# Two half-step mixture-of-experts attention blocks around a decayed retention layer

A Trainium2 kernel in raw Bass, and a series of changes to it. Each change is traced through the code, then its result is given.

The kernel runs `PHASES` = 8 phases of 32 units: four chunks of 512 tokens pass once through the first expert block and once through the second, with retention on a chunk after its first pass. In each unit tensor forms one 128-row slice of an expert's hidden layer (`up`) and, three units later, its share of the down projection (`down`), with weights and activations split into a rounded high part and a low remainder. Scalar applies the relu, the high splits of the weights and half of those of the hidden layer, vector does the other high splits, the low splits, gating and normalisation, and gpsimd adds expert outputs into `facc` and forms the weight remainders. While phase j runs its experts, attention, softmax and gates for phase j + 1 and the fold and retention of phase j - 1 are interleaved at fixed unit numbers. Every queue runs in its own program order, and counting semaphores alone order the queues against each other.

## The inputs

The reference program's inputs, by name, type and shape:

~~~text
L0_attn_x: float32 [8, 256, 128]
L0_attn_decay_logit: float32 []
L0_attn_out_scale: float32 []
L0_attn_q_scale: float32 [128]
L0_attn_k_scale: float32 [128]
L0_ffn_Wq: float32 [128, 128]
L0_ffn_bq: float32 [128]
L0_ffn_Wk: float32 [128, 128]
L0_ffn_bk: float32 [128]
L0_ffn_Wv: float32 [128, 128]
L0_ffn_bv: float32 [128]
L0_ffn_Wo: float32 [128, 128]
L0_ffn_bo: float32 [128]
L0_ffn_Wg: float32 [128, 8]
L0_ffn_bg: float32 [8]
L0_ffn_W1: float32 [8, 128, 512]
L0_ffn_b1: float32 [8, 512]
L0_ffn_W2: float32 [8, 512, 128]
L0_ffn_b2: float32 [8, 128]
~~~

## The kernel

This version passes the check below.

~~~python
from contextlib import ExitStack
import concourse.bass as bass
from concourse import mybir
F32 = mybir.dt.float32
F32R = mybir.dt.float32r
ALU = mybir.AluOpType
ACT = mybir.ActivationFunctionType
AX_X = mybir.AxisListType.X
P = 128
NCH = 4
CH = 512
TL = CH // P
SEQ = 256
NB = CH // SEQ
NE = 8
DQ = 4
UNITS = NE * DQ
PHASES = 2 * NCH
EPS = 1e-5
LAG = 3
NU = 2
NWR = 4
NHF = 4
NHS = 4
ROW_B1, ROW_B2 = 0, 32
ROW_BQ, ROW_BK, ROW_BV, ROW_BO, ROW_QS, ROW_KS = range(40, 46)
NROWS = 46
AT_NORM = 0
AT_UT, AT_Q, AT_K = 5, 7, 8
AT_SC = (9, 10)
AT_AT = (13, 15)
AT_C, AT_A, AT_LG, AT_GT = 17, 19, 22, 26
AT_FOLD = 7
AT_RNORM = 8
AT_VT = 12
AT_RSC = (14, 16)
AT_R = 19
HI_ON_ACT = [n % 2 == 0 for n in range(UNITS)]
def macaron(nc, x, decay_logit, out_scale, q_scale, k_scale, Wq, bq, Wk, bk, Wv, bv, Wo, bo,
            Wg, bg, W1, b1, W2, b2, shapes, gates_dram, out):
    ctx = ExitStack()
    with ctx:
        def sb(name, shape, dt=F32):
            return ctx.enter_context(nc.sbuf_tensor(name, shape, dt))
        def bank(name):
            return ctx.enter_context(nc.psum_tensor(name, [P, 512], F32))
        def sem(name):
            return ctx.enter_context(nc.semaphore(name))
        xs = sb("xs", [P, NCH * TL, P])
        w1raw = sb("w1raw", [P, NWR, CH])
        w2raw = sb("w2raw", [P, NWR, CH])
        w1hi = sb("w1hi", [P, NE, CH], F32R)
        w1lo = sb("w1lo", [P, NE, CH], F32R)
        w2hi = sb("w2hi", [P, NE, CH], F32R)
        w2lo = sb("w2lo", [P, NE, CH], F32R)
        wq = sb("wq", [P, P])
        wk = sb("wk", [P, P])
        wv = sb("wv", [P, P])
        wo = sb("wo", [P, P])
        wvT = sb("wvT", [P, P])
        wvo = sb("wvo", [P, P])
        bvo = sb("bvo", [P, 1])
        wg = sb("wg", [P, NE])
        bg_all = sb("bg_all", [P, NE])
        prow = sb("prow", [NROWS, P])
        pcol = sb("pcol", [P, NROWS])
        shp = sb("shp", [P, P + 2 * 384])
        ident = shp[:, 0:P]
        expo = shp[:, P:P + 384]
        causal = shp[:, P + 384:P + 768]
        dcy = sb("dcy", [P, 8])
        oscale = sb("oscale", [P, 1])
        dmask = sb("dmask", [P, 384])
        mhalf = sb("mhalf", [P, TL])
        u = sb("u", [P, TL, P])
        v = sb("v", [P, TL, P])
        st_p = sb("st_p", [P, TL, 6])
        mv_p = sb("mv_p", [P, TL, 2])
        rs_p = sb("rs_p", [P, 2, TL])
        st_r = sb("st_r", [P, TL, 6])
        mv_r = sb("mv_r", [P, TL, 2])
        rs_r = sb("rs_r", [P, 2, TL])
        uT = sb("uT", [P, CH])
        qT = sb("qT", [P, CH])
        kT = sb("kT", [P, CH])
        smx = sb("smx", [P, NB, 2])
        nmx = sb("nmx", [P, NB, 2])
        esum = sb("esum", [P, NB, 2])
        rsum = sb("rsum", [P, NB, 2])
        ex = sb("ex", [P, NB, 2, SEQ])
        attn = sb("attn", [P, NB, 2, SEQ])
        attnT = sb("attnT", [P, NB, 2, SEQ])
        cT = sb("cT", [P, CH])
        facc = sb("facc", [P, 2, CH])
        zhi = sb("zhi", [P, 2, CH], F32R)
        zlo = sb("zlo", [P, 2, CH], F32R)
        lg = sb("lg", [P, TL, NE])
        lmx = sb("lmx", [P, TL])
        lsh = sb("lsh", [P, TL, NE])
        lex = sb("lex", [P, TL, NE])
        lsm = sb("lsm", [P, TL])
        lrc = sb("lrc", [P, TL])
        gts = sb("gts", [P, TL, NE])
        gT = sb("gT", [NE, CH])
        gbc = sb("gbc", [P, 2, NE, CH])
        hF = sb("hF", [P, NHF, CH])
        hhi = sb("hhi", [P, NHS, CH], F32R)
        hlo = sb("hlo", [P, NHS, CH], F32R)
        gated = sb("gated", [P, 2, CH])
        rqT = sb("rqT", [P, CH])
        rkT = sb("rkT", [P, CH])
        pT = sb("pT", [P, NB, 384])
        up_ps = [bank(f"up_ps{i}") for i in range(NU)]
        down_ps = [bank(f"down_ps{i}") for i in range(2)]
        p_ps = [bank(f"p_ps{i}") for i in range(2)]
        r_ps = [bank(f"r_ps{i}") for i in range(2)]
        shapes_in = sem("shapes_in")
        x0_in = sem("x0_in")
        xrest_in = sem("xrest_in")
        prow_in = sem("prow_in")
        wattn_in = sem("wattn_in")
        bcast_in = sem("bcast_in")
        w1_in = [sem(f"w1_in{e}") for e in range(NE)]
        w2_in = [sem(f"w2_in{e}") for e in range(NE)]
        mhalf_set = sem("mhalf_set")
        whi_done = sem("whi_done")
        wlo_done = sem("wlo_done")
        pcolT_ready, pcol_done = sem("pcolT_ready"), sem("pcol_done")
        wvT_ready, wvT_done = sem("wvT_ready"), sem("wvT_done")
        wvo_ready, wvo_done = sem("wvo_ready"), sem("wvo_done")
        bvo_ready, bvo_done = sem("bvo_ready"), sem("bvo_done")
        dcy_vec, dcy_act, dmask_done = sem("dcy_vec"), sem("dcy_act"), sem("dmask_done")
        up_ready, relu_done = sem("up_ready"), sem("relu_done")
        hi_act_done, hi_vec_done, lo_done = sem("hi_act_done"), sem("hi_vec_done"), sem("lo_done")
        down_ready, gate_done, sum_done = sem("down_ready"), sem("gate_done"), sem("sum_done")
        p_stat, p_var, p_eps, p_rstd, p_u = (sem(f"p_{n}") for n in ("stat", "var", "eps", "rstd", "u"))
        r_stat, r_var, r_eps, r_rstd, r_v = (sem(f"r_{n}") for n in ("stat", "var", "eps", "rstd", "v"))
        uT_ready, uT_done = sem("uT_ready"), sem("uT_done")
        q_ready, q_done = sem("q_ready"), sem("q_done")
        k_ready, k_done = sem("k_ready"), sem("k_done")
        sc_ready, smx_done, nmx_done = sem("sc_ready"), sem("smx_done"), sem("nmx_done")
        exp_done, rsum_done, attn_done = sem("exp_done"), sem("rsum_done"), sem("attn_done")
        at_ready, at_done = sem("at_ready"), sem("at_done")
        c_ready, c_done = sem("c_ready"), sem("c_done")
        a_ready, z_done, zhi_done, zlo_done = sem("a_ready"), sem("z_done"), sem("zhi_done"), sem("zlo_done")
        lg_ready, lg_done, lmx_done, lsh_done = sem("lg_ready"), sem("lg_done"), sem("lmx_done"), sem("lsh_done")
        lex_done, lsm_done, lrc_done, gts_done = sem("lex_done"), sem("lsm_done"), sem("lrc_done"), sem("gts_done")
        gT_ready, gT_done = sem("gT_ready"), sem("gT_done")
        gates_out = sem("gates_out")
        gbc_in = [sem(f"gbc_in{i}") for i in range(2)]
        fold_ready, fold_done = sem("fold_ready"), sem("fold_done")
        vT_ready, rqk_done = sem("vT_ready"), sem("rqk_done")
        rsc_ready, pT_done = sem("rsc_ready"), sem("pT_done")
        r_ready, rx_done = sem("r_ready"), sem("rx_done")
        stored = sem("stored")
        per_phase = {True: HI_ON_ACT.count(True), False: HI_ON_ACT.count(False)}
        def hi_count(j, n, on_act):
            return per_phase[on_act] * j + HI_ON_ACT[:n + 1].count(on_act)
        def rows_of(chunk):
            return xs[:, bass.ds(chunk * TL, TL), :] if not isinstance(chunk, int) else \
                xs[:, chunk * TL:(chunk + 1) * TL, :]
        def row_tile(chunk, t):
            return xs[:, bass.ds(chunk * TL + t, 1), :] if not isinstance(chunk, int) else \
                xs[:, chunk * TL + t, :]
        def dram_rows(t, chunk0, n):
            return t.rearrange("b s h -> (b s) h").rearrange("(t p) h -> p t h", p=P)[
                :, chunk0 * TL:(chunk0 + n) * TL, :]
        block = ctx.enter_context(nc.Block())
        @block.sync
        def _(sp):
            sp.dma_start(rows_of(0), dram_rows(x, 0, 1)).then_inc(x0_in, 16)
            sp.dma_start(shp[:, :], shapes).then_inc(shapes_in, 16)
            for w, dst in ((Wq, wq), (Wk, wk), (Wv, wv), (Wo, wo), (Wg, wg)):
                sp.dma_start(dst[:, :], w).then_inc(wattn_in, 16)
            def load_expert(e):
                if e >= NWR:
                    sp.wait_ge(wlo_done, 2 * (e - NWR) + 1)
                sp.dma_start(w1raw[:, e % NWR, :], W1[e]).then_inc(w1_in[e], 16)
                if e >= NWR:
                    sp.wait_ge(wlo_done, 2 * (e - NWR) + 2)
                sp.dma_start(w2raw[:, e % NWR, :].rearrange("p (c h) -> p c h", c=DQ),
                             W2[e].rearrange("(c p) h -> p c h", p=P)).then_inc(w2_in[e], 16)
            def spread_gates(k):
                par = k % 2
                sp.wait_ge(gT_done, k + 1)
                if k >= 2:
                    sp.wait_ge(gbc_in[par], 16 * (k // 2))
                sp.dma_start(gates_dram[par], gT[:, :]).then_inc(gates_out, 16)
                sp.wait_ge(gates_out, 16 * (k + 1))
                if k >= 2:
                    sp.wait_ge(gate_done, NE * (k - 1))
                sp.dma_start(gbc[:, par, :, :], gates_dram[par:par + 1].to_broadcast([P, NE, CH])
                             ).then_inc(gbc_in[par], 16)
            def store(j):
                c = j % NCH
                sp.wait_ge(fold_done, j + 1)
                sp.dma_start(dram_rows(out, c, 1), rows_of(c)).then_inc(stored, 16)
            for e in range(NWR):
                load_expert(e)
            spread_gates(0)
            for e in range(NWR, NE):
                load_expert(e)
            for j in range(PHASES):
                if j > NCH:
                    store(j - 1)
                if j + 1 < PHASES:
                    spread_gates(j + 1)
            store(PHASES - 1)
            sp.wait_ge(stored, 16 * NCH)
        @block.tensor
        def _(pe):
            def up(j, n):
                e, d = divmod(n, DQ)
                T = UNITS * j + n
                if n == 0:
                    pe.wait_ge(zlo_done, j + 1)
                if j == 0 and d == 0:
                    pe.wait_ge(wlo_done, 2 * e + 1)
                if T >= NU:
                    pe.wait_ge(relu_done, T - NU + 1)
                dst = up_ps[n % NU][:, :]
                cols = slice(P * d, P * d + P)
                pe.matmul(dst, w1lo[:, e, cols], zhi[:, j % 2, :], start=True, stop=False)
                pe.matmul(dst, w1hi[:, e, cols], zlo[:, j % 2, :], start=False, stop=False)
                pe.matmul(dst, w1hi[:, e, cols], zhi[:, j % 2, :], start=False, stop=True).then_inc(up_ready, 1)
            def down(j, n):
                e, d = divmod(n, DQ)
                T = UNITS * j + n
                if j == 0 and d == 0:
                    pe.wait_ge(wlo_done, 2 * e + 2)
                G = NE * j + e
                if d == 0 and G >= 2:
                    pe.wait_ge(gate_done, G - 1)
                pe.wait_ge(lo_done, T + 1)
                dst = down_ps[e % 2][:, :]
                cols = slice(P * d, P * d + P)
                h = T % NHS
                pe.matmul(dst, w2lo[:, e, cols], hhi[:, h, :], start=(d == 0), stop=False)
                pe.matmul(dst, w2hi[:, e, cols], hlo[:, h, :], start=False, stop=False)
                pe.matmul(dst, w2hi[:, e, cols], hhi[:, h, :], start=False, stop=(d == DQ - 1)
                          ).then_inc(down_ready, 1)
            def transpose_tiles(dst, src_of, done):
                for t in range(TL):
                    last = pe.transpose(dst[:, t * P:(t + 1) * P], src_of(t), ident)
                last.then_inc(done, 1)
            def p_uT(k):
                pe.wait_ge(p_u, k + 1)
                if k >= 1:
                    pe.wait_ge(gT_done, k)
                transpose_tiles(p_ps[0], lambda t: u[:, t, :], uT_ready)
            def p_q(k):
                pe.wait_ge(uT_done, k + 1)
                pe.matmul(p_ps[1][:, :], wq[:, :], uT[:, :], start=True, stop=True).then_inc(q_ready, 1)
            def p_k(k):
                pe.wait_ge(uT_done, k + 1)
                pe.matmul(p_ps[0][:, :], wk[:, :], uT[:, :], start=True, stop=True).then_inc(k_ready, 1)
            def p_scores(k, b):
                pe.wait_ge(q_done, k + 1)
                pe.wait_ge(k_done, k + 1)
                keys = kT[:, b * SEQ:(b + 1) * SEQ]
                for i in range(2):
                    last = pe.matmul(p_ps[1 - b][:, i * SEQ:(i + 1) * SEQ],
                                     qT[:, b * SEQ + i * P:b * SEQ + (i + 1) * P], keys, start=True, stop=True)
                last.then_inc(sc_ready, 1)
            def p_attnT(k, b):
                pe.wait_ge(attn_done, NB * k + b + 1)
                for kt in range(2):
                    for i in range(2):
                        at = kt * SEQ + i * P
                        last = pe.transpose(p_ps[1 - b][:, at:at + P], attn[:, b, i, kt * P:(kt + 1) * P], ident)
                last.then_inc(at_ready, 1)
            def p_context(k):
                pe.wait_ge(at_done, NB * (k + 1))
                for b in range(NB):
                    for kt in range(2):
                        last = pe.matmul(p_ps[1][:, b * SEQ:(b + 1) * SEQ], u[:, 2 * b + kt, :],
                                         attnT[:, b, kt, :], start=(kt == 0), stop=(kt == 1))
                last.then_inc(c_ready, 1)
            def p_project(k):
                pe.wait_ge(c_done, k + 1)
                if k == 0:
                    pe.wait_ge(wvo_done, 1)
                pe.matmul(p_ps[0][:, :], wvo[:, :], cT[:, :], start=True, stop=True).then_inc(a_ready, 1)
            def p_logits(k):
                pe.wait_ge(z_done, k + 1)
                for t in range(TL):
                    last = pe.matmul(p_ps[1][:, t * NE:(t + 1) * NE], facc[:, k % 2, t * P:(t + 1) * P],
                                     wg[:, :], start=True, stop=True)
                last.then_inc(lg_ready, 1)
            def p_gatesT(k):
                pe.wait_ge(gts_done, k + 1)
                for t in range(TL):
                    last = pe.transpose(p_ps[0][0:NE, t * P:(t + 1) * P], gts[:, t, :], ident)
                last.then_inc(gT_ready, 1)
            def fold(j):
                pe.wait_ge(sum_done, NE * (j + 1))
                if 1 <= j <= NCH:
                    pe.wait_ge(rx_done, j)
                elif j > NCH:
                    pe.wait_ge(fold_done, j)
                transpose_tiles(r_ps[0], lambda t: facc[:, j % 2, t * P:(t + 1) * P], fold_ready)
            def r_vT(c):
                pe.wait_ge(r_v, c + 1)
                transpose_tiles(r_ps[1], lambda t: v[:, t, :], vT_ready)
            def r_scores(c, b):
                pe.wait_ge(rqk_done, c + 1)
                o = b * SEQ
                pe.matmul(r_ps[b][:, 0:P], rkT[:, o:o + P], rqT[:, o:o + P], start=True, stop=True)
                pe.matmul(r_ps[b][:, P:P + SEQ], rkT[:, o + P:o + SEQ], rqT[:, o:o + SEQ],
                          start=True, stop=True).then_inc(rsc_ready, 1)
            def r_retrieve(c):
                pe.wait_ge(pT_done, NB * (c + 1))
                for b in range(NB):
                    t0 = r_ps[0][:, (2 * b) * P:(2 * b + 1) * P]
                    t1 = r_ps[0][:, (2 * b + 1) * P:(2 * b + 2) * P]
                    pe.matmul(t0, pT[:, b, 0:P], v[:, 2 * b, :], start=True, stop=False)
                    pe.matmul(t0, pT[:, b, P:2 * P], v[:, 2 * b + 1, :], start=False, stop=True)
                    last = pe.matmul(t1, pT[:, b, 2 * P:3 * P], v[:, 2 * b + 1, :], start=True, stop=True)
                last.then_inc(r_ready, 1)
            pe.wait_ge(shapes_in, 16)
            p_uT(0)
            pe.wait_ge(wattn_in, 16 * 5)
            p_q(0)
            p_k(0)
            pe.wait_ge(prow_in, 16 * 8)
            pe.transpose(up_ps[0][:, 0:NROWS], prow[:, :], ident[0:NROWS, 0:NROWS]).then_inc(pcolT_ready, 1)
            pe.transpose(up_ps[1][:, 0:P], wv[:, :], ident).then_inc(wvT_ready, 1)
            pe.wait_ge(wvT_done, 1)
            pe.matmul(down_ps[0][:, 0:P], wvT[:, :], wo[:, :], start=True, stop=True).then_inc(wvo_ready, 1)
            pe.wait_ge(pcol_done, 1)
            pe.matmul(down_ps[1][:, 0:1], wo[:, :], pcol[:, ROW_BV:ROW_BV + 1], start=True, stop=True
                      ).then_inc(bvo_ready, 1)
            for b in range(NB):
                p_scores(0, b)
            for b in range(NB):
                p_attnT(0, b)
            p_context(0)
            p_project(0)
            p_logits(0)
            p_gatesT(0)
            pe.wait_ge(wvo_done, 1)
            pe.wait_ge(bvo_done, 1)
            for j in range(PHASES):
                for n in range(UNITS):
                    up(j, n)
                    if n >= LAG:
                        down(j, n - LAG)
                    elif j >= 1:
                        down(j - 1, UNITS + n - LAG)
                    if j >= 1:
                        if n == AT_FOLD:
                            fold(j - 1)
                        if j <= NCH:
                            if n == AT_VT:
                                r_vT(j - 1)
                            if n in AT_RSC:
                                r_scores(j - 1, AT_RSC.index(n))
                            if n == AT_R:
                                r_retrieve(j - 1)
                    k = j + 1
                    if k < PHASES:
                        if n == AT_UT:
                            p_uT(k)
                        if n == AT_Q:
                            p_q(k)
                        if n == AT_K:
                            p_k(k)
                        if n in AT_SC:
                            p_scores(k, AT_SC.index(n))
                        if n in AT_AT:
                            p_attnT(k, AT_AT.index(n))
                        if n == AT_C:
                            p_context(k)
                        if n == AT_A:
                            p_project(k)
                        if n == AT_LG:
                            p_logits(k)
                        if n == AT_GT:
                            p_gatesT(k)
            for n in range(UNITS - LAG, UNITS):
                down(PHASES - 1, n)
            fold(PHASES - 1)
        @block.scalar
        def _(act):
            for row, src in ((ROW_B1, b1.rearrange("e (c d) -> (e c) d", c=DQ)), (ROW_B2, b2)):
                act.dma_start(prow[row:row + src.shape[0], :], src).then_inc(prow_in, 16)
            for row, src in ((ROW_BQ, bq), (ROW_BK, bk), (ROW_BV, bv), (ROW_BO, bo),
                             (ROW_QS, q_scale), (ROW_KS, k_scale)):
                act.dma_start(prow[row:row + 1, :], src.rearrange("(a h) -> a h", a=1)).then_inc(prow_in, 16)
            act.dma_start(bg_all[:, :], bg.rearrange("(a e) -> a e", a=1).to_broadcast([P, NE])).then_inc(bcast_in, 16)
            act.dma_start(dcy[:, 0:1], decay_logit.to_broadcast([P, 1])).then_inc(bcast_in, 16)
            act.dma_start(oscale[:, :], out_scale.to_broadcast([P, 1])).then_inc(bcast_in, 16)
            act.dma_start(xs[:, TL:, :], dram_rows(x, 1, NCH - 1)).then_inc(xrest_in, 16)
            def relu(j, n):
                T = UNITS * j + n
                act.wait_ge(up_ready, T + 1)
                if T >= NHF:
                    act.wait_ge(lo_done, T - NHF + 1)
                act.activation(hF[:, T % NHF, :], up_ps[n % NU][:, :], ACT.Relu,
                               bias=pcol[:, ROW_B1 + n:ROW_B1 + n + 1]).then_inc(relu_done, 1)
            def hi(j, n):
                T = UNITS * j + n
                if T >= NHS:
                    act.wait_ge(down_ready, T - NHS + 1)
                act.wait_ge(relu_done, T + 1)
                act.copy(hhi[:, T % NHS, :], hF[:, T % NHF, :]).then_inc(hi_act_done, 1)
            def split_w_hi(e):
                act.wait_ge(w1_in[e], 16)
                act.copy(w1hi[:, e, :], w1raw[:, e % NWR, :]).then_inc(whi_done, 1)
                act.wait_ge(w2_in[e], 16)
                act.copy(w2hi[:, e, :], w2raw[:, e % NWR, :]).then_inc(whi_done, 1)
            def p_uT(k):
                act.wait_ge(uT_ready, k + 1)
                if k >= 1:
                    act.wait_ge(z_done, k)
                act.copy(uT[:, :], p_ps[0][:, :]).then_inc(uT_done, 1)
            def p_q(k):
                act.wait_ge(q_ready, k + 1)
                act.activation(qT[:, :], p_ps[1][:, :], ACT.Identity, bias=pcol[:, ROW_BQ:ROW_BQ + 1]
                               ).then_inc(q_done, 1)
            def p_k(k):
                act.wait_ge(k_ready, k + 1)
                act.activation(kT[:, :], p_ps[0][:, :], ACT.Identity, bias=pcol[:, ROW_BK:ROW_BK + 1]
                               ).then_inc(k_done, 1)
            def p_exp(k, b):
                act.wait_ge(nmx_done, NB * k + b + 1)
                if k >= 1:
                    act.wait_ge(attn_done, NB * (k - 1) + b + 1)
                for i in range(2):
                    last = act.activation(ex[:, b, i, :], p_ps[1 - b][:, i * SEQ:(i + 1) * SEQ], ACT.Exp,
                                          bias=nmx[:, b, i:i + 1], scale=SCALE, accum_out=esum[:, b, i:i + 1])
                last.then_inc(exp_done, 1)
            def p_attnT(k, b):
                act.wait_ge(at_ready, NB * k + b + 1)
                act.copy(attnT[:, b, :, :].rearrange("p a s -> p (a s)"), p_ps[1 - b][:, :]).then_inc(at_done, 1)
            def p_context(k):
                act.wait_ge(c_ready, k + 1)
                act.copy(cT[:, :], p_ps[1][:, :]).then_inc(c_done, 1)
            def p_gate_exp(k):
                act.wait_ge(lsh_done, k + 1)
                act.activation(lex[:, :, :], lsh[:, :, :], ACT.Exp).then_inc(lex_done, 1)
            def p_gatesT(k):
                act.wait_ge(gT_ready, k + 1)
                if k >= 1:
                    act.wait_ge(gates_out, 16 * k)
                act.copy(gT[:, :], p_ps[0][0:NE, :]).then_inc(gT_done, 1)
            def r_qk(c):
                act.wait_ge(vT_ready, c + 1)
                act.activation(rqT[:, :], r_ps[1][:, :], ACT.Copy, scale=pcol[:, ROW_QS:ROW_QS + 1])
                act.activation(rkT[:, :], r_ps[1][:, :], ACT.Copy, scale=pcol[:, ROW_KS:ROW_KS + 1]
                               ).then_inc(rqk_done, 1)
            p_uT(0)
            act.wait_ge(pcolT_ready, 1)
            act.copy(pcol[:, :], up_ps[0][:, 0:NROWS]).then_inc(pcol_done, 1)
            act.wait_ge(wvT_ready, 1)
            act.copy(wvT[:, :], up_ps[1][:, 0:P]).then_inc(wvT_done, 1)
            act.wait_ge(pcol_done, 1)
            p_q(0)
            p_k(0)
            act.wait_ge(wvo_ready, 1)
            act.copy(wvo[:, :], down_ps[0][:, 0:P]).then_inc(wvo_done, 1)
            for b in range(NB):
                p_exp(0, b)
            for b in range(NB):
                p_attnT(0, b)
            split_w_hi(0)
            p_context(0)
            split_w_hi(1)
            p_gate_exp(0)
            p_gatesT(0)
            for j in range(PHASES):
                for n in range(UNITS):
                    relu(j, n)
                    if HI_ON_ACT[n]:
                        hi(j, n)
                    if j == 0:
                        if n % 3 == 1 and n // 3 + 2 < NE:
                            split_w_hi(n // 3 + 2)
                        if n == 24:
                            act.wait_ge(dcy_vec, 2)
                            act.activation(dcy[:, 3:4], dcy[:, 2:3], ACT.Exp, scale=-1.0).then_inc(dcy_act, 1)
                            act.wait_ge(dcy_act, 1)
                            act.activation(dcy[:, 4:5], dcy[:, 3:4], ACT.Ln, bias=1.0).then_inc(dcy_act, 1)
                        if n == 27:
                            act.wait_ge(dcy_vec, 4)
                            act.activation(dmask[:, :], expo, ACT.Exp, scale=dcy[:, 6:7]).then_inc(dcy_act, 1)
                    if 1 <= j <= NCH and n == AT_VT:
                        r_qk(j - 1)
                    k = j + 1
                    if k < PHASES:
                        if n == AT_UT:
                            p_uT(k)
                        if n == AT_Q:
                            p_q(k)
                        if n == AT_K:
                            p_k(k)
                        if n in AT_SC:
                            p_exp(k, AT_SC.index(n))
                        if n in AT_AT:
                            p_attnT(k, AT_AT.index(n))
                        if n == AT_C:
                            p_context(k)
                        if n == AT_LG:
                            p_gate_exp(k)
                        if n == AT_GT:
                            p_gatesT(k)
        @block.vector
        def _(dve):
            def hi(j, n):
                T = UNITS * j + n
                if T >= NHS:
                    dve.wait_ge(down_ready, T - NHS + 1)
                dve.wait_ge(relu_done, T + 1)
                dve.tensor_copy(hhi[:, T % NHS, :], hF[:, T % NHF, :]).then_inc(hi_vec_done, 1)
            def lo(j, n):
                T = UNITS * j + n
                if T >= NHS:
                    dve.wait_ge(down_ready, T - NHS + 1)
                dve.wait_ge(hi_act_done if HI_ON_ACT[n] else hi_vec_done, hi_count(j, n, HI_ON_ACT[n]))
                dve.tensor_tensor(hlo[:, T % NHS, :], hF[:, T % NHF, :], hhi[:, T % NHS, :].bitcast(F32),
                                  ALU.subtract).then_inc(lo_done, 1)
            def gate(j, e):
                G = NE * j + e
                dve.wait_ge(down_ready, UNITS * j + DQ * (e + 1))
                if e == 0:
                    dve.wait_ge(gbc_in[j % 2], 16 * (j // 2 + 1))
                if G >= 2:
                    dve.wait_ge(sum_done, G - 1)
                dve.scalar_tensor_tensor(out=gated[:, e % 2, :], in0=down_ps[e % 2][:, :],
                                         scalar=pcol[:, ROW_B2 + e:ROW_B2 + e + 1],
                                         in1=gbc[:, j % 2, e, :], op0=ALU.add, op1=ALU.mult).then_inc(gate_done, 1)
            def norm_stats(chunk, count, st, mv, rs, stat, var, eps):
                for t in range(TL):
                    last = dve.bn_stats(st[:, t, :], row_tile(chunk, t))
                last.then_inc(stat, 1)
                dve.wait_ge(stat, count)
                for t in range(TL):
                    last = dve.bn_aggr(mv[:, t, :], st[:, t, :])
                last.then_inc(var, 1)
                dve.wait_ge(var, count)
                dve.tensor_scalar(rs[:, 0, :], mv[:, :, 1], EPS, None, ALU.add).then_inc(eps, 1)
            def norm_apply(chunk, count, dst, mv, rs, rstd, done):
                dve.wait_ge(rstd, count)
                for t in range(TL):
                    last = dve.tensor_scalar(dst[:, t, :], row_tile(chunk, t), mv[:, t, 0:1], rs[:, 1, t:t + 1],
                                             ALU.subtract, ALU.mult)
                last.then_inc(done, 1)
            def p_norm_stats(k):
                c = k % NCH
                if k == 1:
                    dve.wait_ge(xrest_in, 16)
                if k >= NCH:
                    dve.wait_ge(rx_done, c + 1)
                norm_stats(c, k + 1, st_p, mv_p, rs_p, p_stat, p_var, p_eps)
            def p_norm(k):
                if k >= 1:
                    dve.wait_ge(c_ready, k)
                norm_apply(k % NCH, k + 1, u, mv_p, rs_p, p_rstd, p_u)
            def p_max(k, b):
                dve.wait_ge(sc_ready, NB * k + b + 1)
                dve.tensor_reduce(smx[:, b, :], p_ps[1 - b][:, :].rearrange("p (i s) -> p i s", i=2),
                                  AX_X, ALU.max).then_inc(smx_done, 1)
                dve.wait_ge(smx_done, NB * k + b + 1)
                dve.tensor_scalar(nmx[:, b, :], smx[:, b, :], -SCALE, None, ALU.mult).then_inc(nmx_done, 1)
            def p_attn(k, b):
                dve.wait_ge(exp_done, NB * k + b + 1)
                dve.reciprocal(rsum[:, b, :], esum[:, b, :]).then_inc(rsum_done, 1)
                dve.wait_ge(rsum_done, NB * k + b + 1)
                for i in range(2):
                    last = dve.tensor_scalar(attn[:, b, i, :], ex[:, b, i, :], rsum[:, b, i:i + 1], None, ALU.mult)
                last.then_inc(attn_done, 1)
            def p_z(k):
                par = k % 2
                dve.wait_ge(a_ready, k + 1)
                if k == 0:
                    dve.wait_ge(bvo_done, 1)
                dve.scalar_tensor_tensor(out=facc[:, par, :], in0=p_ps[0][:, :], scalar=bvo[:, 0:1],
                                         in1=uT[:, :], op0=ALU.add, op1=ALU.add).then_inc(z_done, 1)
                dve.wait_ge(z_done, k + 1)
                dve.tensor_copy(zhi[:, par, :], facc[:, par, :]).then_inc(zhi_done, 1)
            def p_zlo(k):
                par = k % 2
                dve.wait_ge(zhi_done, k + 1)
                dve.tensor_tensor(zlo[:, par, :], facc[:, par, :], zhi[:, par, :].bitcast(F32),
                                  ALU.subtract).then_inc(zlo_done, 1)
            def p_gate_shift(k):
                dve.wait_ge(lg_ready, k + 1)
                if k == 0:
                    dve.wait_ge(bcast_in, 48)
                dve.tensor_tensor(lg[:, :, :], p_ps[1][:, 0:TL * NE].rearrange("p (t e) -> p t e", t=TL),
                                  bg_all[:, :].unsqueeze(1).to_broadcast([P, TL, NE]), ALU.add).then_inc(lg_done, 1)
                dve.wait_ge(lg_done, k + 1)
                dve.tensor_reduce(lmx[:, :], lg[:, :, :], AX_X, ALU.max).then_inc(lmx_done, 1)
                dve.wait_ge(lmx_done, k + 1)
                dve.tensor_tensor(lsh[:, :, :], lg[:, :, :], lmx[:, :].unsqueeze(2).to_broadcast([P, TL, NE]),
                                  ALU.subtract).then_inc(lsh_done, 1)
            def p_gate_norm(k):
                dve.wait_ge(lex_done, k + 1)
                dve.tensor_reduce(lsm[:, :], lex[:, :, :], AX_X, ALU.add).then_inc(lsm_done, 1)
                dve.wait_ge(lsm_done, k + 1)
                dve.reciprocal(lrc[:, :], lsm[:, :]).then_inc(lrc_done, 1)
                dve.wait_ge(lrc_done, k + 1)
                dve.tensor_tensor(gts[:, :, :], lex[:, :, :], lrc[:, :].unsqueeze(2).to_broadcast([P, TL, NE]),
                                  ALU.mult).then_inc(gts_done, 1)
            def fold(j):
                dve.wait_ge(fold_ready, j + 1)
                rows = rows_of(j % NCH)
                dve.scalar_tensor_tensor(out=rows, in0=r_ps[0][:, :].rearrange("p (t h) -> p t h", t=TL),
                                         scalar=0.5, in1=rows, op0=ALU.mult, op1=ALU.add).then_inc(fold_done, 1)
            def r_norm_stats(c):
                dve.wait_ge(fold_done, c + 1)
                norm_stats(c, c + 1, st_r, mv_r, rs_r, r_stat, r_var, r_eps)
            def r_norm(c):
                norm_apply(c, c + 1, v, mv_r, rs_r, r_rstd, r_v)
            def r_decay(c, b):
                dve.wait_ge(rsc_ready, NB * c + b + 1)
                dve.wait_ge(dmask_done, 1)
                dve.tensor_tensor(pT[:, b, :], r_ps[b][:, 0:384], dmask[:, :], ALU.mult).then_inc(pT_done, 1)
            def r_add(c):
                dve.wait_ge(r_ready, c + 1)
                rows = rows_of(c)
                dve.scalar_tensor_tensor(out=rows, in0=r_ps[0][:, :].rearrange("p (t h) -> p t h", t=TL),
                                         scalar=oscale[:, 0:1], in1=rows, op0=ALU.mult, op1=ALU.add
                                         ).then_inc(rx_done, 1)
            dve.wait_ge(x0_in, 16)
            p_norm_stats(0)
            p_norm(0)
            dve.wait_ge(bvo_ready, 1)
            dve.wait_ge(pcol_done, 1)
            dve.tensor_tensor(bvo[:, :], down_ps[1][:, 0:1], pcol[:, ROW_BO:ROW_BO + 1], ALU.add).then_inc(bvo_done, 1)
            for b in range(NB):
                p_max(0, b)
            for b in range(NB):
                p_attn(0, b)
            p_z(0)
            p_zlo(0)
            p_gate_shift(0)
            p_gate_norm(0)
            dve.wait_ge(bcast_in, 48)
            dve.tensor_scalar(dcy[:, 1:2], dcy[:, 0:1], -1.0, None, ALU.mult).then_inc(dcy_vec, 1)
            dve.wait_ge(dcy_vec, 1)
            dve.tensor_tensor(dcy[:, 2:3], dcy[:, 0:1], dcy[:, 1:2], ALU.max).then_inc(dcy_vec, 1)
            dve.tensor_scalar(dcy[:, 5:6], dcy[:, 0:1], 0.0, None, ALU.min).then_inc(dcy_vec, 1)
            for j in range(PHASES):
                k = j + 1
                for n in range(UNITS):
                    if j >= 1:
                        if n == AT_FOLD:
                            fold(j - 1)
                        if j <= NCH:
                            if n == AT_RNORM:
                                r_norm_stats(j - 1)
                            if n == AT_RNORM + 2:
                                r_norm(j - 1)
                            if n in AT_RSC:
                                r_decay(j - 1, AT_RSC.index(n))
                            if n == AT_R:
                                r_add(j - 1)
                    if k < PHASES:
                        if n == AT_NORM:
                            p_norm_stats(k)
                        if n == AT_NORM + 2:
                            p_norm(k)
                        if n in AT_SC:
                            p_max(k, AT_SC.index(n))
                        if n - 1 in AT_SC:
                            p_attn(k, AT_SC.index(n - 1))
                        if n == AT_A:
                            p_z(k)
                        if n == AT_A + 1:
                            p_zlo(k)
                        if n == AT_LG:
                            p_gate_shift(k)
                        if n == AT_LG + 1:
                            p_gate_norm(k)
                    if j == 0 and n == 26:
                        dve.wait_ge(dcy_act, 2)
                        dve.wait_ge(dcy_vec, 3)
                        dve.tensor_tensor(dcy[:, 6:7], dcy[:, 5:6], dcy[:, 4:5], ALU.subtract).then_inc(dcy_vec, 1)
                    if j == 0 and n == 29:
                        dve.wait_ge(dcy_act, 3)
                        dve.tensor_tensor(dmask[:, :], dmask[:, :], causal, ALU.mult).then_inc(dmask_done, 1)
                    if not HI_ON_ACT[n]:
                        hi(j, n)
                    lo(j, n)
                    m = n - LAG - 1
                    if m >= 0 and m % DQ == DQ - 1:
                        gate(j, m // DQ)
                    elif m < 0 and (m + UNITS) % DQ == DQ - 1 and j >= 1:
                        gate(j - 1, NE - 1)
            gate(PHASES - 1, NE - 1)
            fold(PHASES - 1)
        @block.gpsimd
        def _(pool):
            def rstd(count, rs, eps, done):
                pool.wait_ge(eps, count)
                pool.tensor_tensor(rs[:, 1, :], rs[:, 0, :], mhalf[:, :], ALU.pow).then_inc(done, 1)
            def split_w_lo(e):
                pool.wait_ge(whi_done, 2 * e + 1)
                pool.tensor_tensor(w1lo[:, e, :], w1raw[:, e % NWR, :], w1hi[:, e, :].bitcast(F32), ALU.subtract
                                   ).then_inc(wlo_done, 1)
                pool.wait_ge(whi_done, 2 * e + 2)
                pool.tensor_tensor(w2lo[:, e, :], w2raw[:, e % NWR, :], w2hi[:, e, :].bitcast(F32), ALU.subtract
                                   ).then_inc(wlo_done, 1)
            def add(j, e):
                G = NE * j + e
                pool.wait_ge(gate_done, G + 1)
                if G >= 1:
                    pool.wait_ge(sum_done, G)
                acc = facc[:, j % 2, :]
                pool.tensor_tensor(acc, acc, gated[:, e % 2, :], ALU.add).then_inc(sum_done, 1)
            pool.memset(mhalf[:, :], -0.5).then_inc(mhalf_set, 1)
            pool.wait_ge(mhalf_set, 1)
            rstd(1, rs_p, p_eps, p_rstd)
            split_w_lo(0)
            split_w_lo(1)
            for j in range(PHASES):
                if j + 1 < PHASES:
                    rstd(j + 2, rs_p, p_eps, p_rstd)
                if j >= 1:
                    add(j - 1, NE - 1)
                    if j <= NCH:
                        rstd(j, rs_r, r_eps, r_rstd)
                for e in range(NE - 1):
                    if j == 0 and e + 2 < NE:
                        split_w_lo(e + 2)
                    add(j, e)
            add(PHASES - 1, NE - 1)
SCALE = float(P) ** -0.5
_INS = ["L0_attn_x", "L0_attn_decay_logit", "L0_attn_out_scale", "L0_attn_q_scale", "L0_attn_k_scale",
        "L0_ffn_Wq", "L0_ffn_bq", "L0_ffn_Wk", "L0_ffn_bk", "L0_ffn_Wv", "L0_ffn_bv", "L0_ffn_Wo",
        "L0_ffn_bo", "L0_ffn_Wg", "L0_ffn_bg", "L0_ffn_W1", "L0_ffn_b1", "L0_ffn_W2", "L0_ffn_b2"]
def kernel(**inputs):
    import numpy as np
    import concourse.bacc as bacc
    from concourse.bass_utils import run_bass_kernel_spmd as run
    nc = bacc.Bacc("TRN2", target_bir_lowering=False, num_devices=1)
    arrays, args = {}, []
    for name in _INS:
        a = np.ascontiguousarray(inputs[name])
        if a.ndim == 0:
            a = a.reshape(1, 1)
        arrays[f"in_{name}"] = a
        args.append(nc.dram_tensor(f"in_{name}", a.shape, mybir.dt.from_np(a.dtype), kind="ExternalInput").ap())
    s = np.arange(P)[:, None]
    diff = np.concatenate([s - np.arange(P)[None, :], s + P - np.arange(SEQ)[None, :]], axis=1)
    shapes = np.concatenate([np.eye(P), np.maximum(diff - 1, 0), diff > 0], axis=1).astype(np.float32)
    arrays["shapes"] = shapes
    args.append(nc.dram_tensor("shapes", shapes.shape, F32, kind="ExternalInput").ap())
    args.append(nc.dram_tensor("gates_scratch", (2, NE, CH), F32, kind="Internal").ap())
    x = inputs["L0_attn_x"]
    args.append(nc.dram_tensor("out_0", tuple(x.shape), F32, kind="ExternalOutput").ap())
    macaron(nc, *args)
    r = run(nc, [arrays], core_ids=[0])
    return r.results[0]["out_0"]
~~~

## The check

Each version is built for the chip and then run in the instruction-level simulator with its race detector on. The run must end, and the outputs must be finite and agree with the reference within bounds. A version can fail by a data race (a PSUM bank conflict among them), a semaphore race, a deadlock, NaN or inf, wrong values, a read of memory that it has not written, or a refusal by the build. The simulator fills memory that was never written with NaN and refuses most reads of bytes that still belong to an earlier tile.

## Change 1, to the kernel above

This one passes the check and is taken as given; a later change starts from it.

~~~diff
--- before.py
+++ after.py
@@ -173,12 +173,12 @@
             for w, dst in ((Wq, wq), (Wk, wk), (Wv, wv), (Wo, wo), (Wg, wg)):
                 sp.dma_start(dst[:, :], w).then_inc(wattn_in, 16)
             def load_expert(e):
-                if e >= NWR:
-                    sp.wait_ge(wlo_done, 2 * (e - NWR) + 1)
-                sp.dma_start(w1raw[:, e % NWR, :], W1[e]).then_inc(w1_in[e], 16)
-                if e >= NWR:
-                    sp.wait_ge(wlo_done, 2 * (e - NWR) + 2)
-                sp.dma_start(w2raw[:, e % NWR, :].rearrange("p (c h) -> p c h", c=DQ),
+                if e >= 4:
+                    sp.wait_ge(wlo_done, 2 * (e - 4) + 1)
+                sp.dma_start(w1raw[:, e % 4, :], W1[e]).then_inc(w1_in[e], 16)
+                if e >= 4:
+                    sp.wait_ge(wlo_done, 2 * (e - 4) + 2)
+                sp.dma_start(w2raw[:, e % 4, :].rearrange("p (c h) -> p c h", c=DQ),
                              W2[e].rearrange("(c p) h -> p c h", p=P)).then_inc(w2_in[e], 16)
             def spread_gates(k):
                 par = k % 2
~~~

## Change 2, on top of change 1

~~~diff
--- before.py
+++ after.py
@@ -19,7 +19,6 @@
 EPS = 1e-5
 LAG = 3
 NU = 2
-NWR = 4
 NHF = 4
 NHS = 4
 ROW_B1, ROW_B2 = 0, 32
@@ -30,8 +29,8 @@
 AT_SC = (9, 10)
 AT_AT = (13, 15)
 AT_C, AT_A, AT_LG, AT_GT = 17, 19, 22, 26
-AT_FOLD = 7
-AT_RNORM = 8
+AT_FOLD = 5
+AT_RNORM = 7
 AT_VT = 12
 AT_RSC = (14, 16)
 AT_R = 19
@@ -47,8 +46,8 @@
         def sem(name):
             return ctx.enter_context(nc.semaphore(name))
         xs = sb("xs", [P, NCH * TL, P])
-        w1raw = sb("w1raw", [P, NWR, CH])
-        w2raw = sb("w2raw", [P, NWR, CH])
+        w1raw = sb("w1raw", [P, 4, CH])
+        w2raw = sb("w2raw", [P, 4, CH])
         w1hi = sb("w1hi", [P, NE, CH], F32R)
         w1lo = sb("w1lo", [P, NE, CH], F32R)
         w2hi = sb("w2hi", [P, NE, CH], F32R)
@@ -195,10 +194,10 @@
                 c = j % NCH
                 sp.wait_ge(fold_done, j + 1)
                 sp.dma_start(dram_rows(out, c, 1), rows_of(c)).then_inc(stored, 16)
-            for e in range(NWR):
+            for e in range(4):
                 load_expert(e)
             spread_gates(0)
-            for e in range(NWR, NE):
+            for e in range(4, NE):
                 load_expert(e)
             for j in range(PHASES):
                 if j > NCH:
@@ -318,13 +317,13 @@
                     last = pe.matmul(t1, pT[:, b, 2 * P:3 * P], v[:, 2 * b + 1, :], start=True, stop=True)
                 last.then_inc(r_ready, 1)
             pe.wait_ge(shapes_in, 16)
+            pe.wait_ge(prow_in, 16 * 8)
+            pe.transpose(up_ps[0][:, 0:NROWS], prow[:, :], ident[0:NROWS, 0:NROWS]).then_inc(pcolT_ready, 1)
+            pe.wait_ge(wattn_in, 16 * 5)
+            pe.transpose(up_ps[1][:, 0:P], wv[:, :], ident).then_inc(wvT_ready, 1)
             p_uT(0)
-            pe.wait_ge(wattn_in, 16 * 5)
             p_q(0)
             p_k(0)
-            pe.wait_ge(prow_in, 16 * 8)
-            pe.transpose(up_ps[0][:, 0:NROWS], prow[:, :], ident[0:NROWS, 0:NROWS]).then_inc(pcolT_ready, 1)
-            pe.transpose(up_ps[1][:, 0:P], wv[:, :], ident).then_inc(wvT_ready, 1)
             pe.wait_ge(wvT_done, 1)
             pe.matmul(down_ps[0][:, 0:P], wvT[:, :], wo[:, :], start=True, stop=True).then_inc(wvo_ready, 1)
             pe.wait_ge(pcol_done, 1)
@@ -406,9 +405,9 @@
                 act.copy(hhi[:, T % NHS, :], hF[:, T % NHF, :]).then_inc(hi_act_done, 1)
             def split_w_hi(e):
                 act.wait_ge(w1_in[e], 16)
-                act.copy(w1hi[:, e, :], w1raw[:, e % NWR, :]).then_inc(whi_done, 1)
+                act.copy(w1hi[:, e, :], w1raw[:, e % 4, :]).then_inc(whi_done, 1)
                 act.wait_ge(w2_in[e], 16)
-                act.copy(w2hi[:, e, :], w2raw[:, e % NWR, :]).then_inc(whi_done, 1)
+                act.copy(w2hi[:, e, :], w2raw[:, e % 4, :]).then_inc(whi_done, 1)
             def p_uT(k):
                 act.wait_ge(uT_ready, k + 1)
                 if k >= 1:
@@ -449,12 +448,12 @@
                 act.activation(rqT[:, :], r_ps[1][:, :], ACT.Copy, scale=pcol[:, ROW_QS:ROW_QS + 1])
                 act.activation(rkT[:, :], r_ps[1][:, :], ACT.Copy, scale=pcol[:, ROW_KS:ROW_KS + 1]
                                ).then_inc(rqk_done, 1)
-            p_uT(0)
             act.wait_ge(pcolT_ready, 1)
             act.copy(pcol[:, :], up_ps[0][:, 0:NROWS]).then_inc(pcol_done, 1)
             act.wait_ge(wvT_ready, 1)
             act.copy(wvT[:, :], up_ps[1][:, 0:P]).then_inc(wvT_done, 1)
             act.wait_ge(pcol_done, 1)
+            p_uT(0)
             p_q(0)
             p_k(0)
             act.wait_ge(wvo_ready, 1)
@@ -465,7 +464,6 @@
                 p_attnT(0, b)
             split_w_hi(0)
             p_context(0)
-            split_w_hi(1)
             p_gate_exp(0)
             p_gatesT(0)
             for j in range(PHASES):
@@ -474,8 +472,8 @@
                     if HI_ON_ACT[n]:
                         hi(j, n)
                     if j == 0:
-                        if n % 3 == 1 and n // 3 + 2 < NE:
-                            split_w_hi(n // 3 + 2)
+                        if n % 3 == 0 and n // 3 + 1 < NE:
+                            split_w_hi(n // 3 + 1)
                         if n == 24:
                             act.wait_ge(dcy_vec, 2)
                             act.activation(dcy[:, 3:4], dcy[:, 2:3], ACT.Exp, scale=-1.0).then_inc(dcy_act, 1)
@@ -697,10 +695,10 @@
                 pool.tensor_tensor(rs[:, 1, :], rs[:, 0, :], mhalf[:, :], ALU.pow).then_inc(done, 1)
             def split_w_lo(e):
                 pool.wait_ge(whi_done, 2 * e + 1)
-                pool.tensor_tensor(w1lo[:, e, :], w1raw[:, e % NWR, :], w1hi[:, e, :].bitcast(F32), ALU.subtract
+                pool.tensor_tensor(w1lo[:, e, :], w1raw[:, e % 4, :], w1hi[:, e, :].bitcast(F32), ALU.subtract
                                    ).then_inc(wlo_done, 1)
                 pool.wait_ge(whi_done, 2 * e + 2)
-                pool.tensor_tensor(w2lo[:, e, :], w2raw[:, e % NWR, :], w2hi[:, e, :].bitcast(F32), ALU.subtract
+                pool.tensor_tensor(w2lo[:, e, :], w2raw[:, e % 4, :], w2hi[:, e, :].bitcast(F32), ALU.subtract
                                    ).then_inc(wlo_done, 1)
             def add(j, e):
                 G = NE * j + e
@@ -713,7 +711,6 @@
             pool.wait_ge(mhalf_set, 1)
             rstd(1, rs_p, p_eps, p_rstd)
             split_w_lo(0)
-            split_w_lo(1)
             for j in range(PHASES):
                 if j + 1 < PHASES:
                     rstd(j + 2, rs_p, p_eps, p_rstd)
@@ -722,8 +719,8 @@
                     if j <= NCH:
                         rstd(j, rs_r, r_eps, r_rstd)
                 for e in range(NE - 1):
-                    if j == 0 and e + 2 < NE:
-                        split_w_lo(e + 2)
+                    if j == 0:
+                        split_w_lo(e + 1)
                     add(j, e)
             add(PHASES - 1, NE - 1)
 SCALE = float(P) ** -0.5
~~~

The change replaces `NWR` by 4, moves `AT_FOLD` and `AT_RNORM` earlier, reorders the tensor and scalar prologues, and issues the weight splits of experts 1 to 7 later, all in the main loop. Two things are to be checked: whether `split_w_hi` and `split_w_lo` serve every expert once, in order, without a circular wait with `up`, and whether `fold` at its new position can receive `sum_done` from work queued earlier.

Scalar calls `split_w_hi(0)` in the prologue and `split_w_hi(n // 3 + 1)` at n = 0, 3, ..., 18, which gives experts 1 to 7. Gpsimd calls `split_w_lo(0)`, then `split_w_lo(e + 1)` for e = 0 to 6. Each expert comes once and in order, so `whi_done` 2e + 1 and 2e + 2 stand for expert e. `up(0, 4e)` needs `split_w_lo(e)`, queued from e = 2 on behind `add(0, e - 2)`. That add needs `gate(0, e - 2)`, on vector at n = 4e - 1, whose last `down` tensor queues at n = 4e - 2. Scalar's `split_w_hi(e)` stands at n = 3(e - 1), and for e of 4 or more its load waits for `split_w_lo(e - 4)`. All of it precedes `up(0, 4e)`, so no circle closes. In the prologues tensor and scalar both handle `prow`, `wv`, then `p_uT(0)`.

`fold(j - 1)` on tensor at n = 5 waits for `sum_done` 8j. The last `down` of phase j - 1 is queued at n = 2, and vector issues `gate(j - 1, NE - 1)` at n = 3. In phase j gpsimd's final `add` stands behind only `rstd(j + 2, ...)`, fed by vector at n = 0. `r_norm_stats` at n = 7 follows vector's own fold at n = 5.

Verdict: it passes the check.

Result: the version passed the check.

## Change 3, on top of change 2

~~~diff
--- before.py
+++ after.py
@@ -464,6 +464,7 @@
                 p_attnT(0, b)
             split_w_hi(0)
             p_context(0)
+            split_w_hi(1)
             p_gate_exp(0)
             p_gatesT(0)
             for j in range(PHASES):
~~~

A call of `split_w_hi(1)` is added to the scalar queue's prologue, between `p_context(0)` and `p_gate_exp(0)`. Two things are to be checked: whether the `whi_done` counts that `split_w_lo(e)` awaits still stand for expert `e`, and whether every write of `w1hi[:, 1, :]` and `w2hi[:, 1, :]` is ordered against their readers on the other queues.

The prologue now calls `split_w_hi(0)` and `split_w_hi(1)`, and the main loop at n = 0 calls `split_w_hi(n // 3 + 1)`, which is expert 1 again. `whi_done` reaches 4 in the prologue and 6 after the repeat; expert 2 at n = 3 brings 7 and 8. `split_w_lo(2)` waits for 5 and 6, so its counts now come from the repeated expert 1. The counts no longer stand for their experts.

`split_w_lo(1)` reads `w1hi[:, 1, :]` on gpsimd once `whi_done` is 3, which the prologue already supplies. The repeated copy writes the same slice from scalar. Its own wait, `act.wait_ge(w1_in[e], 16)`, concerns the load only. Ahead of it `relu(0, 0)` waits for `up_ready` 1, and `up(0, 0)` waited for `wlo_done` 1, the first half of `split_w_lo(0)`.

Nothing that scalar has awaited covers `wlo_done` 3, so write and read of `w1hi[:, 1, :]` are unordered. This race is met before the count fault, because the fifth `whi_done` increment is this very copy's.

Verdict: it fails with a data race.

Result: the version failed with a data race.

~~~text
RaceCondition: Single-core race (core 0)
WRITE(w1hi) without proper synchronization with prior op READ(w1hi) which is Pool instruction #11, but this WRITE is only synchronized with Pool instructions through #8.
Prior Instruction I-6104 :  PL TensorTensor wait:S[whi_done]>=3 out=[dt.float32r@w1lo_set+512:[[4096, 128], [1, 512]]] in=[dt.float32@w1raw_set+512:[[2048, 128], [1, 512]], dt.float32@w1hi_set+512:[[4096, 128], [1, 512]]] op=AluOpType.subtract  update:S[wlo_done]++1
Current Instruction I-2816 : ACT TensorCopy wait:S[w1_in1]>=16 out=[dt.float32r@w1hi_set+512:[[4096, 128], [1, 512]]] in=[dt.float32@w1raw_set+512:[[2048, 128], [1, 512]]]  update:S[whi_done]++1
~~~

## Change 4, to the kernel above

~~~diff
--- before.py
+++ after.py
@@ -677,7 +677,6 @@
                         dve.wait_ge(dcy_act, 2)
                         dve.wait_ge(dcy_vec, 3)
                         dve.tensor_tensor(dcy[:, 6:7], dcy[:, 5:6], dcy[:, 4:5], ALU.subtract).then_inc(dcy_vec, 1)
-                    if j == 0 and n == 29:
                         dve.wait_ge(dcy_act, 3)
                         dve.tensor_tensor(dmask[:, :], dmask[:, :], causal, ALU.mult).then_inc(dmask_done, 1)
                     if not HI_ON_ACT[n]:
@@ -697,10 +696,10 @@
                 pool.tensor_tensor(rs[:, 1, :], rs[:, 0, :], mhalf[:, :], ALU.pow).then_inc(done, 1)
             def split_w_lo(e):
                 pool.wait_ge(whi_done, 2 * e + 1)
-                pool.tensor_tensor(w1lo[:, e, :], w1raw[:, e % NWR, :], w1hi[:, e, :].bitcast(F32), ALU.subtract
+                pool.tensor_tensor(w1lo[:, e, :], w1raw[:, e % 4, :], w1hi[:, e, :].bitcast(F32), ALU.subtract
                                    ).then_inc(wlo_done, 1)
                 pool.wait_ge(whi_done, 2 * e + 2)
-                pool.tensor_tensor(w2lo[:, e, :], w2raw[:, e % NWR, :], w2hi[:, e, :].bitcast(F32), ALU.subtract
+                pool.tensor_tensor(w2lo[:, e, :], w2raw[:, e % 4, :], w2hi[:, e, :].bitcast(F32), ALU.subtract
                                    ).then_inc(wlo_done, 1)
             def add(j, e):
                 G = NE * j + e
~~~

The vector queue's multiplication of `dmask` by `causal` moves from `n == 29` to `n == 26`, and `split_w_lo` indexes its raw slots with 4 for `NWR`. Two things are to be checked: whether the scalar queue can reach `n == 27` and raise `dcy_act` to 3 while vector waits at `n == 26`, and whether `split_w_lo` reads the slots that `split_w_hi` reads.

Vector at n = 26 raises `dcy_vec` to 4 and then waits for `dcy_act` 3, with `lo(0, 25)` already issued. Scalar raises the third count at n = 27, after `relu(0, 26)`, `hi(0, 26)`, `p_gatesT(1)` and `relu(0, 27)`. The two relus need `lo_done` 23 and 24, and `hi(0, 26)` needs `down_ready` 23, from `down(0, 22)`, which needs `lo_done` 23. `p_gatesT(1)` needs `gT_ready` 2 from tensor at n = 26, which needs `gts_done` 2, raised by vector at n = 23. On tensor, `up(0, 27)` needs `relu_done` 26, and the `down(0, 23)` queued before it needs `lo_done` 24. Every vector count wanted was queued by n = 23, and `dcy_vec` 4 precedes the wait. Scalar therefore reaches the `Exp`, and `dcy_act` 3 places it ahead of the product with `causal`.

`split_w_hi` indexes `w1raw` and `w2raw` with `e % NWR`, and `NWR` is 4. `split_w_lo` now writes `e % 4`, so experts 0 to 7 select slots 0, 1, 2, 3, 0, 1, 2, 3 on both queues. `load_expert` refills slot `e % NWR` for e of 4 or more after `wlo_done` 2(e - 4) + 1 and + 2, the counts of those reads.

Verdict: it passes the check.

Result: the version passed the check.

## Change 5, on top of change 2

~~~diff
--- before.py
+++ after.py
@@ -479,7 +479,6 @@
                             act.activation(dcy[:, 3:4], dcy[:, 2:3], ACT.Exp, scale=-1.0).then_inc(dcy_act, 1)
                             act.wait_ge(dcy_act, 1)
                             act.activation(dcy[:, 4:5], dcy[:, 3:4], ACT.Ln, bias=1.0).then_inc(dcy_act, 1)
-                        if n == 27:
                             act.wait_ge(dcy_vec, 4)
                             act.activation(dmask[:, :], expo, ACT.Exp, scale=dcy[:, 6:7]).then_inc(dcy_act, 1)
                     if 1 <= j <= NCH and n == AT_VT:
@@ -675,7 +674,6 @@
                         dve.wait_ge(dcy_act, 2)
                         dve.wait_ge(dcy_vec, 3)
                         dve.tensor_tensor(dcy[:, 6:7], dcy[:, 5:6], dcy[:, 4:5], ALU.subtract).then_inc(dcy_vec, 1)
-                    if j == 0 and n == 29:
                         dve.wait_ge(dcy_act, 3)
                         dve.tensor_tensor(dmask[:, :], dmask[:, :], causal, ALU.mult).then_inc(dmask_done, 1)
                     if not HI_ON_ACT[n]:
~~~

The scalar queue's `Exp` into `dmask` moves from `n == 27` to `n == 24`, and the vector queue's product with `causal` moves from `n == 29` to `n == 26`. Two things are to be checked: whether vector can raise `dcy_vec` to 4 at `n == 26` while scalar waits at `n == 24`, and whether `dcy_act` orders the `Exp` into `dmask` before the product.

The vector prologue raises `dcy_vec` three times, for `dcy[:, 1:2]`, `dcy[:, 2:3]` and `dcy[:, 5:6]`. The fourth increment belongs to `dcy[:, 6:7]`, which vector issues at n = 26. Scalar now waits for `dcy_vec` 4 at n = 24, after `relu(0, 24)` and `hi(0, 24)`, with `relu_done` at 25 and `dcy_act` going to 2.

Vector can finish n = 24, since `lo(0, 24)` needs that `hi` and `down_ready` 21, which that `hi` awaited too. At n = 25 `HI_ON_ACT[25]` is False, so vector itself runs `hi(0, 25)`, which waits for `relu_done` 26. That count comes from `relu(0, 25)`, queued on scalar behind the wait for `dcy_vec` 4. Scalar thus waits for vector's n = 26, and vector waits at n = 25 for scalar's n = 25. The circle is closed, and gpsimd, sync and tensor stop behind these two.

The second place is ordered rightly: the `Exp` is the third increment of `dcy_act`, and `dve.wait_ge(dcy_act, 3)` stands before the product with `causal`. Neither instruction is reached, because the deadlock comes ahead of both.

Verdict: it deadlocks.

Result: the version deadlocked.

~~~text
DeadlockException: Deadlock detected!
simulate(): machine quiescent with 13 timeline(s) still parked — deadlock:
  Core 0: ACT waits for DVE, DVE waits for ACT.
  Core 0: ACT is stuck at I-2971 (Activation, kernel.py:483): dcy_vec (Sem133) is 3 and must be >= 4. DVE I-4427 (TensorTensor, kernel.py:676) would add 1, but comes 4 instructions after I-4421, where DVE is stuck.
  Core 0: DVE is stuck at I-4421 (TensorCopy, kernel.py:511): relu_done (Sem137) is 25 and must be >= 26. ACT I-2974 (Activation, kernel.py:398) would add 1, but comes 2 instructions after I-2971, where ACT is stuck; 230 more instructions would add to it.
[cut]
~~~

## Change 6, to the kernel above

~~~diff
--- before.py
+++ after.py
@@ -195,10 +195,10 @@
                 c = j % NCH
                 sp.wait_ge(fold_done, j + 1)
                 sp.dma_start(dram_rows(out, c, 1), rows_of(c)).then_inc(stored, 16)
-            for e in range(NWR):
+            for e in range(4):
                 load_expert(e)
             spread_gates(0)
-            for e in range(NWR, NE):
+            for e in range(4, NE):
                 load_expert(e)
             for j in range(PHASES):
                 if j > NCH:
@@ -318,13 +318,13 @@
                     last = pe.matmul(t1, pT[:, b, 2 * P:3 * P], v[:, 2 * b + 1, :], start=True, stop=True)
                 last.then_inc(r_ready, 1)
             pe.wait_ge(shapes_in, 16)
+            pe.wait_ge(prow_in, 16 * 8)
+            pe.transpose(up_ps[0][:, 0:NROWS], prow[:, :], ident[0:NROWS, 0:NROWS]).then_inc(pcolT_ready, 1)
+            pe.wait_ge(wattn_in, 16 * 5)
+            pe.transpose(up_ps[1][:, 0:P], wv[:, :], ident).then_inc(wvT_ready, 1)
             p_uT(0)
-            pe.wait_ge(wattn_in, 16 * 5)
             p_q(0)
             p_k(0)
-            pe.wait_ge(prow_in, 16 * 8)
-            pe.transpose(up_ps[0][:, 0:NROWS], prow[:, :], ident[0:NROWS, 0:NROWS]).then_inc(pcolT_ready, 1)
-            pe.transpose(up_ps[1][:, 0:P], wv[:, :], ident).then_inc(wvT_ready, 1)
             pe.wait_ge(wvT_done, 1)
             pe.matmul(down_ps[0][:, 0:P], wvT[:, :], wo[:, :], start=True, stop=True).then_inc(wvo_ready, 1)
             pe.wait_ge(pcol_done, 1)
~~~

The tensor queue's transposes of `prow` and `wv` move ahead of `p_uT(0)`, and the sync queue's expert loops use 4 for `NWR`. Two things are to be checked: whether the tensor prologue and the unchanged scalar prologue, which starts with `p_uT(0)`, avoid a circular wait, and whether each moved transpose follows the `shapes_in`, `prow_in` or `wattn_in` waits for its operands.

Scalar issues its eight `prow` transfers at the head of its queue, and sync issues the five `wattn_in` loads ahead of any wait. Tensor's new first steps wait only for `shapes_in`, `prow_in` and `wattn_in`, so they need no scalar compute. `p_uT(0)` then needs `p_u` 1, which vector and gpsimd raise without tensor. Scalar's opening `p_uT(0)` receives `uT_ready` and raises `uT_done` to 1, which frees `p_q(0)` and `p_k(0)` on tensor. Tensor next waits for `wvT_done`; scalar reaches that copy after `pcolT_ready` and `wvT_ready`, both raised earlier. Each wait looks to work queued before it, so no circle forms. The transposes use `up_ps[0]` and `up_ps[1]`, apart from `p_ps`.

The `prow` transpose reads `prow` and `ident`, and follows `shapes_in` 16 and `prow_in` 128, the sum of eight transfers. The `wv` transpose follows `wattn_in` 80, the sum of five. The Trainium skill ("DMA: Bandwidth & Descriptors") states that the full 16 of a transfer means its data has landed; with every increment counted, all operands have. The sync loops' 4 equals `NWR`.

Verdict: it passes the check.

Result: the version passed the check.
